# Sparsemax cross-attention block followed by a sine-cosine magnitude feed-forward

A Trainium2 kernel in raw Bass, and a series of changes to it. Each change is traced through the code, then its result is given.

The kernel handles B batches of L rows each (8 and 100 in the check), with 16 heads in DC = 4 groups of G = 4, and writes `out` one batch at a time. Each engine runs its own queue of `one_pass(b)`: the first and last passes are unrolled, and a hardware loop covers those between. A pass scores batch b while it finishes the attention, output projection and feed-forward of batch b - 1 and prepares queries, keys and context for batch b + 1. The tensor queue rotates through two PSUM slots of `work`, the scalar queue empties them, the vector queue finds the sparsemax thresholds and the norms, gpsimd pads the queries and adds the residual bias, and the sync queue loads and stores. Order between the queues comes mainly from named semaphores with running counts; some that only the vector queue uses are cleared between uses.

## The inputs

The reference program's inputs, by name, type and shape:

~~~text
x: float32 [8, 100, 512]
ctx_1024: float32 [8, 722, 512]
L0_xattn_Wq: float32 [512, 512]
L0_xattn_bq: float32 [512]
L0_xattn_Wk: float32 [512, 512]
L0_xattn_bk: float32 [512]
L0_xattn_Wv: float32 [512, 512]
L0_xattn_bv: float32 [512]
L0_xattn_Wo: float32 [512, 512]
L0_xattn_bo: float32 [512]
L0_ffn_theta: float32 [512, 512]
L0_ffn_phi: float32 [512, 512]
L0_ffn_theta_noise: float32 [512, 512]
L0_ffn_phi_noise: float32 [512, 512]
~~~

## The kernel

This version passes the check below.

~~~python
from contextlib import ExitStack
import concourse.bass as bass
from concourse import mybir
F32 = mybir.dt.float32
BF16 = mybir.dt.bfloat16
I32 = mybir.dt.int32
ALU = mybir.AluOpType
ACT = mybir.ActivationFunctionType
AX = mybir.AxisListType.X
P = 128
TWO_PI = 6.283185307179586
TWO_PI_HI = 6.28125
TWO_PI_LO = TWO_PI - TWO_PI_HI
ROUND = 1.5 * 2.0 ** 23
PI_BELOW = 3.1415925
LN_EPS = 1e-5
SUM_TOL = 1e-5
TOP = 40
PIECES = 12
NEWTON_MAX = 28
LOWEST = -3.0e38
class Ring:
    def __init__(self, per_pass):
        self.n, self.per_pass, self.passes = 0, per_pass, 0
    def take(self):
        n = self.n
        self.n += 1
        return n % 2, n, n + self.passes * self.per_pass if self.per_pass else n
def build_kernel(nc, x, ctx_in, Wq, bq, Wk, bk, Wv, bv, Wo, bo, theta, phi, theta_noise, phi_noise, out):
    B, L, D = x.shape
    N = ctx_in.shape[1]
    H = 16
    DH = D // H
    DC = D // P
    G = H // DC
    NC = -(-N // P)
    LAST = N - (NC - 1) * P
    HALF = N // 2
    TH = NC // 2 * L
    SCALE = float(DH) ** -0.5
    NCAND = 8 * PIECES
    cuts = [N * i // PIECES for i in range(PIECES + 1)]
    USES = H + 1 + NC // 2 + 1 + 1 + NC // 2 + 1 + DC
    assert D == DC * P and H == DC * G and N == 2 * HALF and NC % 2 == 0 and USES % 2 == 0
    es = ExitStack()
    with es:
        def sb(name, shape, dt=F32):
            return es.enter_context(nc.sbuf_tensor(name, shape, dt))
        def sem(name):
            return es.enter_context(nc.semaphore(name))
        wq, wk, wv, wo = (sb(n, [P, DC, D]) for n in ("wq", "wk", "wv", "wo"))
        wcos, wsin = sb("wcos", [P, DC, D]), sb("wsin", [P, DC, D])
        ctx_nat = sb("ctx_nat", [P, NC, D])
        ctxT = sb("ctxT", [P, DC, NC * P])
        kT = sb("kT", [P, DC, N])
        v = sb("v", [P, NC, D])
        S = sb("S", [P, H, NC * P])
        pT = sb("pT", [P, G, NC * L])
        qz = sb("qz", [P, DC, G, L])
        q_raw = sb("q_raw", [P, DC, L])
        aT = sb("aT", [P, DC, L])
        xT, x2T = sb("xT", [P, DC, L]), sb("x2T", [P, DC, L])
        ident = sb("ident", [P, P])
        ones = sb("ones", [P, 1])
        bk_c, bq_c, bv_c = sb("bk_c", [P, DC]), sb("bq_c", [P, DC]), sb("bv_c", [P, DC])
        bo_b = sb("bo_b", [L, D])
        xq, xr, xn, x1, x2n, att = (sb(n, [L, D]) for n in ("xq", "xr", "xn", "x1", "x2n", "att"))
        sq = sb("sq", [L, 2, D])
        cand = sb("cand", [L, G, NCAND])
        top = sb("top", [L, G, TOP])
        topz, csum, gk = (sb(n, [L, G, TOP]) for n in ("topz", "csum", "gk"))
        chain0, inv_k = sb("chain0", [L, G, TOP]), sb("inv_k", [L, G, TOP])
        g_max = sb("g_max", [L, G])
        neg_tau = sb("neg_tau", [L, H])
        row_sum = sb("row_sum", [L, H])
        flag = sb("flag", [L, G])
        flag_i = sb("flag_i", [1, G], I32)
        again = sb("again", [P, 32])
        againT = sb("againT", [P, 32])
        again_m = sb("again_m", [P, 1])
        again_i = sb("again_i", [P, 1], I32)
        count, inv_count, total, delta = (sb(n, [L, 1]) for n in ("count", "inv_count", "total", "delta"))
        eps_t = sb("eps_t", [L, 1])
        eps_c = eps_t[:, :]
        scratch = sb("scratch", [L, N], BF16)
        st1, mv1, sd1 = sb("st1", [L, 6]), sb("mv1", [L, 2]), sb("sd1", [L, 2])
        st2, mv2, sd2 = sb("st2", [L, 6]), sb("mv2", [L, 2]), sb("sd2", [L, 2])
        work = es.enter_context(nc.psum_tensor("work", [P, 2, 2, 512], F32))
        tps = es.enter_context(nc.psum_tensor("tps", [P, 2, 512], F32))
        mix_bank = es.enter_context(nc.psum_tensor("mix_bank", [P, 512], F32))
        flag_bank = es.enter_context(nc.psum_tensor("flag_bank", [P, 512], F32))
        mix_ps, flag_ps = mix_bank[:, 0:L], flag_bank[0:1, 0:G]
        in_ctx, in_xq, in_xr = sem("in_ctx"), sem("in_xq"), sem("in_xr")
        in_wk, in_wq, in_wv, in_wo = sem("in_wk"), sem("in_wq"), sem("in_wv"), sem("in_wo")
        in_bias, in_angle = sem("in_bias"), sem("in_angle")
        stored = sem("stored")
        pad_zero, ident0, const_ready, bq_scaled = (sem("pad_zero"), sem("ident0"), sem("const_ready"), sem("bq_scaled"))
        dve_const, angle_step = sem("dve_const"), sem("angle_step")
        angle_ready, ffn_w = sem("angle_ready"), sem("ffn_w")
        work_full = sem("work_full")
        xT_ready, q_raw_ready, qz_ready = (sem(n) for n in ("xT_ready", "q_raw_ready", "qz_ready"))
        ctxT_ready, k_ready, v_ready = sem("ctxT_ready"), sem("k_ready"), sem("v_ready")
        s_ready, tau_ready, relu_done = sem("s_ready"), sem("tau_ready"), sem("relu_done")
        flag_ready, flag_sum, verified = sem("flag_ready"), sem("flag_sum"), sem("verified")
        pT_full, pT_ready, mix_full, mix_read = (sem(n) for n in ("pT_full", "pT_ready", "mix_full", "mix_read"))
        att_ready, x1_ready, res_ready = (sem(n) for n in ("att_ready", "x1_ready", "res_ready"))
        find, tau_step, check_step, fix = sem("find"), sem("tau_step"), sem("check_step"), sem("fix")
        scores_seen = sem("scores_seen")
        ln1_stat, ln1_sd, ln1_step, xn_ready = (sem(n) for n in ("ln1_stat", "ln1_sd", "ln1_step", "xn_ready"))
        ln2_stat, ln2_sd, ln2_step, x2n_ready = (sem(n) for n in ("ln2_stat", "ln2_sd", "ln2_step", "x2n_ready"))
        x2T_ready, sq_ready, sqsum_ready, root_ready, y_ready = (
            sem(n) for n in ("x2T_ready", "sq_ready", "sqsum_ready", "root_ready", "y_ready"))
        block = es.enter_context(nc.Block())
        def passes(eng, one_pass, ring=None):
            one_pass(0, True, False)
            if ring:
                ring.passes = 0
                start = ring.n
            with eng.Fori(1, B - 1) as b:
                if ring:
                    ring.passes = b - 1
                one_pass(b, False, False)
            if ring:
                ring.passes = 0
                assert ring.n - start == ring.per_pass
                ring.n = start + (B - 2) * ring.per_pass
            one_pass(B - 1, False, True)
        @block.sync
        def _(sp):
            def load_ctx(b):
                sp.wait_ge(ctxT_ready, NC // 2 * b)
                src = ctx_in[bass.ds(b, 1), :, :]
                sp.dma_start(ctx_nat[:, 0:NC - 1, :],
                             src[:, 0:(NC - 1) * P, :].rearrange("a (c p) d -> p (a c) d", p=P)).then_inc(in_ctx, 16)
                sp.dma_start(ctx_nat[0:LAST, NC - 1, :],
                             src[:, (NC - 1) * P:N, :].rearrange("a p d -> p (a d)")).then_inc(in_ctx, 16)
            def load_x(buf, b, done):
                sp.dma_start(buf[:, :], x[bass.ds(b, 1), :, :].rearrange("a l d -> l (a d)")).then_inc(done, 16)
            def weight(dst, src, done):
                sp.dma_start(dst, src.rearrange("(c p) n -> p c n", p=P)).then_inc(done, 16)
            load_x(xq, 0, in_xq)
            sp.wait_ge(pad_zero, 1)
            load_ctx(0)
            for dst, src in ((bq_c, bq), (bk_c, bk), (bv_c, bv)):
                sp.dma_start(dst[:, :], src.rearrange("(m p) -> p m", p=P),
                             allow_slow_non_contiguous=True).then_inc(in_bias, 16)
            sp.dma_start(bo_b[:, :], bo.rearrange("(a n) -> a n", a=1).broadcast_to([L, D])).then_inc(in_bias, 16)
            weight(wq[:, :, :], Wq, in_wq)
            weight(wk[:, :, :], Wk, in_wk)
            weight(wcos[:, :, :], theta, in_angle)
            weight(v[:, 0:DC, :], theta_noise, in_angle)
            weight(wsin[:, :, :], phi, in_angle)
            weight(wo[:, :, :], Wo, in_wo)
            weight(wv[:, :, :], Wv, in_wv)
            sp.wait_ge(angle_step, 1)
            weight(v[:, 0:DC, :], phi_noise, in_angle)
            def one_pass(b, first, last):
                if not last:
                    sp.wait_ge(xn_ready, b + 1)
                    load_x(xq, b + 1, in_xq)
                if first:
                    load_x(xr, 0, in_xr)
                else:
                    sp.wait_ge(x1_ready, b)
                    load_x(xr, b, in_xr)
                if not last:
                    load_ctx(b + 1)
                if not first:
                    store(b - 1)
            def store(b):
                sp.wait_ge(y_ready, b + 1)
                sp.dma_start(out[bass.ds(b, 1), :, :].rearrange("a l d -> l (a d)"), att[:, :]).then_inc(stored, 16)
            passes(sp, one_pass)
            store(B - 1)
            sp.wait_ge(stored, 16 * B)
        @block.gpsimd
        def _(pool):
            pool.memset(ctx_nat[64:P, NC - 1, :], 0.0).then_inc(pad_zero, 1)
            pool.wait_ge(pad_zero, 1)
            pool.memset(S[:, :, N:NC * P], 0.0).then_inc(pad_zero, 1)
            pool.wait_ge(pad_zero, 2)
            pool.memset(ident[:, :], 0.0).then_inc(ident0, 1)
            pool.wait_ge(ident0, 1)
            pool.affine_select(out=ident[:, :], in_=ident[:, :], compare_op=ALU.not_equal, fill=1.0,
                               base=0, pattern=[[-1, P]], channel_multiplier=1).then_inc(const_ready, 1)
            pool.wait_ge(const_ready, 1)
            pool.memset(ones[:, :], 1.0).then_inc(const_ready, 1)
            pool.wait_ge(const_ready, 2)
            pool.memset(qz[:, :, :, :], 0.0).then_inc(const_ready, 1)
            pool.wait_ge(const_ready, 3)
            pool.wait_ge(in_bias, 64)
            pool.tensor_scalar(bq_c[:, :], bq_c[:, :], SCALE, None, ALU.mult).then_inc(bq_scaled, 1)
            pool.wait_ge(bq_scaled, 1)
            def pad_q(b):
                pool.wait_ge(q_raw_ready, b + 1)
                for j in range(G):
                    r = slice(DH * j, DH * (j + 1))
                    pool.tensor_tensor(qz[r, :, j, :], q_raw[r, :, :],
                                       bq_c[r, :].rearrange("p (m a) -> p m a", a=1).broadcast_to([DH, DC, L]),
                                       ALU.add).then_inc(qz_ready, 1)
                    pool.wait_ge(qz_ready, G * b + j + 1)
            def residual(b):
                pool.wait_ge(in_xr, 16 * (b + 1))
                pool.tensor_tensor(xr[:, :], xr[:, :], bo_b[:, :], ALU.add).then_inc(res_ready, 1)
                pool.wait_ge(res_ready, b + 1)
            pad_q(0)
            def one_pass(b, first, last):
                if not first:
                    pass
                if not last:
                    residual(b)
                    pad_q(b + 1)
                else:
                    residual(b)
            passes(pool, one_pass)
        @block.tensor
        def _(pe):
            ring = Ring(USES)
            def take():
                return work[:, ring.take()[0], :, :]
            def transpose_x(src, psum):
                for c in range(DC):
                    last = nc.tensor.transpose(psum[:, c * L:(c + 1) * L], src[:, c * P:(c + 1) * P], ident[0:L, 0:L])
                return last
            def project(psum, lhs, w):
                for c in range(DC):
                    last = nc.tensor.matmul(psum, lhs(c), w(c), start=(c == 0), stop=(c == DC - 1))
                return last
            def q_of(b):
                pe.wait_ge(xT_ready, b + 1)
                pe.wait_ge(v_ready, NC // 2 * b)
                buf = take()
                for m in range(DC):
                    last = project(buf[:, 0, m * L:(m + 1) * L],
                                   lambda c: wq[:, c, m * P:(m + 1) * P], lambda c: xT[:, c, :])
                last.then_inc(work_full, 1)
            def transpose_ctx(b, x2T_before):
                pe.wait_ge(in_ctx, 32 * (b + 1))
                for i in range(NC // 2):
                    if i == 0:
                        pe.wait_ge(x2T_ready, x2T_before)
                    elif i == 1:
                        pe.wait_ge(q_raw_ready, b + 1)
                    else:
                        pe.wait_ge(ctxT_ready, NC // 2 * b + i - 1)
                    buf = take()
                    for j in range(2):
                        for c in range(DC):
                            last = nc.tensor.transpose(buf[:, j, c * P:(c + 1) * P],
                                                       ctx_nat[:, 2 * i + j, c * P:(c + 1) * P], ident[:, :])
                    last.then_inc(work_full, 1)
            def k_of(b, m, squares_before):
                if m == 0:
                    pe.wait_ge(ctxT_ready, NC // 2 * (b + 1))
                elif m == 1:
                    pe.wait_ge(sq_ready, squares_before)
                else:
                    pe.wait_ge(k_ready, DC * b + m - 1)
                buf = take()
                for half in range(2):
                    last = project(buf[:, half, 0:HALF], lambda c: wk[:, c, m * P:(m + 1) * P],
                                   lambda c: ctxT[:, c, half * HALF:(half + 1) * HALF])
                last.then_inc(work_full, 1)
            def v_of(b, i, first, last_pass):
                if i == 0:
                    pe.wait_ge(s_ready, H * (b + 1))
                elif i == 1:
                    if not first:
                        pe.wait_ge(att_ready, b)
                    if not last_pass:
                        pe.wait_ge(xT_ready, b + 2)
                else:
                    pe.wait_ge(v_ready, NC // 2 * b + i - 1)
                buf = take()
                for j in range(2):
                    kc = 2 * i + j
                    last = project(buf[:, j, :], lambda c: ctxT[:, c, kc * P:(kc + 1) * P], lambda c: wv[:, c, :])
                last.then_inc(work_full, 1)
            def scores(b, h):
                if h == 0:
                    pe.wait_ge(k_ready, DC * (b + 1))
                elif h >= 2:
                    pe.wait_ge(s_ready, H * b + h - 1)
                buf = take()
                for half in range(2):
                    last = nc.tensor.matmul(buf[0:L, half, 0:HALF], qz[:, h // G, h % G, :],
                                            kT[:, h // G, half * HALF:(half + 1) * HALF], start=True, stop=True)
                last.then_inc(work_full, 1)
            def transpose_p(b, g):
                pe.wait_ge(verified, DC * b + g + 1)
                for i in range(2 * G):
                    h, half = G * g + i // 2, i % 2
                    if i >= 2:
                        pe.wait_ge(pT_ready, 2 * H * b + 2 * G * g + i - 1)
                    for c in range(NC // 2):
                        kc = half * NC // 2 + c
                        last = nc.tensor.transpose(tps[:, half, c * L:(c + 1) * L],
                                                   S[0:L, h, kc * P:(kc + 1) * P], ident[0:L, 0:L])
                    last.then_inc(pT_full, 1)
            def mix(b, g):
                pe.wait_ge(pT_ready, 2 * (H * b + G * (g + 1)))
                pe.wait_ge(mix_read, DC * b + g)
                if g == 0:
                    pe.wait_ge(v_ready, NC // 2 * (b + 1))
                for kc in range(NC):
                    for j in range(G):
                        h = G * g + j
                        last = nc.tensor.matmul(mix_ps[DH * j:DH * (j + 1), :], v[:, kc, DH * h:DH * (h + 1)],
                                                pT[:, j, kc * L:(kc + 1) * L],
                                                start=(kc == 0), stop=(kc == NC - 1))
                last.then_inc(mix_full, 1)
            def sum_flags(b, g):
                pe.wait_ge(flag_ready, DC * b + g + 1)
                nc.tensor.matmul(flag_ps, ones[0:L, :], flag[:, :], start=True, stop=True).then_inc(flag_sum, 1)
            def o_of(b, buf):
                pe.wait_ge(mix_read, DC * (b + 1))
                return project(buf[0:L, 0, :], lambda c: aT[:, c, :], lambda c: wo[:, c, :])
            def xT_of(b, buf):
                pe.wait_ge(xn_ready, b + 1)
                return transpose_x(xn, buf[:, 1, :])
            def x2T_of(b, sem_before, value):
                pe.wait_ge(sem_before, value)
                pe.wait_ge(x2n_ready, b + 1)
                transpose_x(x2n, take()[:, 0, :]).then_inc(work_full, 1)
            def ffn_of(b, sem_before, value):
                pe.wait_ge(sem_before, value)
                pe.wait_ge(x2T_ready, b + 1)
                buf = take()
                project(buf[0:L, 0, :], lambda c: x2T[:, c, :], lambda c: wcos[:, c, :])
                project(buf[0:L, 1, :], lambda c: x2T[:, c, :], lambda c: wsin[:, c, :]).then_inc(work_full, 1)
            pe.wait_ge(const_ready, 3)
            xT_of(0, take()).then_inc(work_full, 1)
            pe.wait_ge(in_wq, 16)
            q_of(0)
            transpose_ctx(0, 0)
            pe.wait_ge(in_wk, 16)
            for m in range(DC):
                k_of(0, m, 0)
            pe.wait_ge(in_wo, 16)
            pe.wait_ge(in_wv, 16)
            def one_pass(b, first, last):
                pe.wait_ge(qz_ready, G * (b + 1))
                for g in range(DC):
                    if not first:
                        transpose_p(b - 1, g)
                        if g == 0:
                            sum_flags(b - 1, DC - 1)
                        mix(b - 1, g)
                    for j in range(G):
                        scores(b, G * g + j)
                pe.wait_ge(s_ready, H * (b + 1) - 1)
                buf = take()
                if not first:
                    end = o_of(b - 1, buf)
                if not last:
                    end = xT_of(b + 1, buf)
                end.then_inc(work_full, 1)
                for i in range(NC // 2):
                    v_of(b, i, first, last)
                sum_flags(b, 0)
                if not first:
                    x2T_of(b - 1, v_ready, NC // 2 * b + 2)
                if not last:
                    q_of(b + 1)
                sum_flags(b, 1)
                if not last:
                    transpose_ctx(b + 1, 0 if first else b)
                if not first:
                    pe.wait_ge(ffn_w, 2)
                    if last:
                        ffn_of(b - 1, v_ready, NC // 2 * (b + 1))
                    else:
                        ffn_of(b - 1, ctxT_ready, NC // 2 * (b + 1) + 2)
                if not last:
                    k_of(b + 1, 0, 0)
                    k_of(b + 1, 1, 0 if first else b)
                sum_flags(b, 2)
                if not last:
                    k_of(b + 1, 2, 0)
                    k_of(b + 1, 3, 0)
            passes(pe, one_pass, ring)
            b = B - 1
            for g in range(DC):
                transpose_p(b, g)
                if g == 0:
                    sum_flags(b, DC - 1)
                mix(b, g)
            pe.wait_ge(x2T_ready, b)
            o_of(b, take()).then_inc(work_full, 1)
            x2T_of(b, sq_ready, b)
            ffn_of(b, att_ready, b + 1)
        @block.scalar
        def _(act):
            ring = Ring(USES)
            def empty():
                slot, n, count_now = ring.take()
                act.wait_ge(work_full, count_now + 1)
                return work[:, slot, :, :]
            def copy(dst, src, **kw):
                return nc.scalar.activation(dst, src, ACT.Copy, **kw)
            def q_of(b):
                copy(q_raw[:, :, :], empty()[:, 0, 0:DC * L].rearrange("p (m l) -> p m l", m=DC),
                     scale=SCALE).then_inc(q_raw_ready, 1)
            def ctxT_of(b, i):
                dst = ctxT[:, :, 2 * i * P:2 * (i + 1) * P].rearrange("p c (j k) -> p j c k", j=2)
                src = empty()
                for j in range(2):
                    last = copy(dst[:, j, :, :], src[:, j, :].rearrange("p (c k) -> p c k", c=DC))
                last.then_inc(ctxT_ready, 1)
            def k_of(b, m):
                nc.scalar.activation(kT[:, m, :].rearrange("p (a n) -> p a n", a=2), empty()[:, :, 0:HALF],
                                     ACT.Identity, bias=bk_c[:, m:m + 1]).then_inc(k_ready, 1)
            def v_of(b, i):
                copy(v[:, 2 * i:2 * i + 2, :], empty()[:, :, :]).then_inc(v_ready, 1)
            def s_of(b, h):
                copy(S[0:L, h, 0:N].rearrange("p (a n) -> p a n", a=2),
                     empty()[0:L, :, 0:HALF]).then_inc(s_ready, 1)
            def relu(b, h):
                if h % G == 0:
                    act.wait_ge(tau_ready, DC * b + h // G + 1)
                nc.scalar.activation(S[0:L, h, 0:N], S[0:L, h, 0:N], ACT.Relu, bias=neg_tau[:, h:h + 1],
                                     accum_out=row_sum[:, h:h + 1]).then_inc(relu_done, 1)
            def pT_of(b, g):
                act.wait_ge(mix_full, DC * b + g)
                for i in range(2 * G):
                    act.wait_ge(pT_full, 2 * H * b + 2 * G * g + i + 1)
                    copy(pT[:, i // 2, i % 2 * TH:(i % 2 + 1) * TH], tps[:, i % 2, 0:TH]).then_inc(pT_ready, 1)
            def mix_of(b, g):
                act.wait_ge(mix_full, DC * b + g + 1)
                nc.scalar.activation(aT[:, g, :], mix_ps, ACT.Identity, bias=bv_c[:, g:g + 1]).then_inc(mix_read, 1)
            def ln_sd(b, mv, sd, stat, done):
                act.wait_ge(stat, b + 1)
                nc.scalar.activation(sd[:, 0:1], mv[:, 1:2], ACT.Sqrt, bias=eps_c).then_inc(done, 1)
            def squares(b):
                nc.scalar.activation(sq[:, :, :], empty()[0:L, :, :], ACT.Square).then_inc(sq_ready, 1)
            def root(b):
                act.wait_ge(sqsum_ready, b + 1)
                nc.scalar.activation(sq[:, 0, :], sq[:, 1, :], ACT.Sqrt).then_inc(root_ready, 1)
            def x2T_of(b):
                copy(x2T[:, :, :], empty()[:, 0, 0:DC * L].rearrange("p (m l) -> p m l", m=DC))\
                    .then_inc(x2T_ready, 1)
            def sines(i, buf):
                act.wait_ge(angle_ready, i + 1)
                nc.scalar.activation(buf[:, :, :], buf[:, :, :], ACT.Sin).then_inc(ffn_w, 1)
            act.wait_ge(dve_const, 3)
            ln_sd(0, mv1, sd1, ln1_stat, ln1_sd)
            copy(xT[:, :, :], empty()[:, 1, 0:DC * L].rearrange("p (m l) -> p m l", m=DC))\
                .then_inc(xT_ready, 1)
            q_of(0)
            for i in range(NC // 2):
                ctxT_of(0, i)
            act.wait_ge(in_bias, 64)
            for m in range(DC):
                k_of(0, m)
            def one_pass(b, first, last):
                for g in range(DC):
                    if not first:
                        pT_of(b - 1, g)
                        mix_of(b - 1, g)
                    for j in range(G):
                        s_of(b, G * g + j)
                        if g == DC - 1:
                            relu(b, j)
                    if g == 1 and not last:
                        ln_sd(b + 1, mv1, sd1, ln1_stat, ln1_sd)
                src = empty()
                if not first:
                    act.wait_ge(stored, 16 * (b - 1))
                    copy(att[:, :], src[0:L, 0, :]).then_inc(att_ready, 1)
                if not last:
                    copy(xT[:, :, :], src[:, 1, 0:DC * L].rearrange("p (m l) -> p m l", m=DC)).then_inc(xT_ready, 1)
                relu(b, G)
                if first:
                    act.wait_ge(angle_step, 9)
                v_of(b, 0)
                relu(b, G + 1)
                v_of(b, 1)
                if first:
                    sines(0, wcos)
                    sines(1, wsin)
                else:
                    ln_sd(b - 1, mv2, sd2, ln2_stat, ln2_sd)
                relu(b, G + 2)
                v_of(b, 2)
                relu(b, G + 3)
                if not first:
                    x2T_of(b - 1)
                relu(b, 2 * G)
                if not last:
                    q_of(b + 1)
                relu(b, 2 * G + 1)
                if not last:
                    ctxT_of(b + 1, 0)
                relu(b, 2 * G + 2)
                if not last:
                    ctxT_of(b + 1, 1)
                relu(b, 2 * G + 3)
                if not last:
                    ctxT_of(b + 1, 2)
                if not first:
                    squares(b - 1)
                for m in range(DC):
                    if not last:
                        k_of(b + 1, m)
                    relu(b, 3 * G + m)
                    if m == 1 and not first:
                        root(b - 1)
            passes(act, one_pass, ring)
            b = B - 1
            for g in range(DC):
                pT_of(b, g)
                mix_of(b, g)
            act.wait_ge(stored, 16 * (B - 1))
            copy(att[:, :], empty()[0:L, 0, :]).then_inc(att_ready, 1)
            ln_sd(b, mv2, sd2, ln2_stat, ln2_sd)
            x2T_of(b)
            squares(b)
            root(b)
        @block.vector
        def _(dve):
            FIND = G + G * (2 * TOP // 8 - 1)
            def layer_norm(b, src, in_wait, stats, mv, sd, dst, stat, sd_done, step, done):
                dve.sem_clear(step)
                in_wait()
                nc.vector.bn_stats(stats[:, :], src[:, :]).then_inc(step, 1)
                dve.wait_ge(step, 1)
                nc.vector.bn_aggr(mv[:, :], stats[:, :]).then_inc(stat, 1)
                dve.wait_ge(sd_done, b + 1)
                nc.vector.reciprocal(sd[:, 1:2], sd[:, 0:1]).then_inc(step, 1)
                dve.wait_ge(step, 2)
                nc.vector.tensor_scalar(dst[:, :], src[:, :], mv[:, 0:1], sd[:, 1:2],
                                        ALU.subtract, ALU.mult).then_inc(done, 1)
            def ln1(b):
                layer_norm(b, xq, lambda: dve.wait_ge(in_xq, 16 * (b + 1)), st1, mv1, sd1, xn,
                           ln1_stat, ln1_sd, ln1_step, xn_ready)
            def thresholds(b, g):
                base = step = 0
                dve.wait_ge(s_ready, H * b + G * (g + 1))
                dve.sem_inc(scores_seen, 1)
                dve.sem_clear(find)
                dve.sem_clear(tau_step)
                for j in range(G):
                    h = G * g + j
                    for i in range(PIECES):
                        last = nc.vector.max(cand[:, j, 8 * i:8 * i + 8], S[0:L, h, cuts[i]:cuts[i + 1]])
                    last.then_inc(find, 1)
                n = G
                for r in range(TOP // 8):
                    for j in range(G):
                        dve.wait_ge(find, base + n - G + j + 1)
                        nc.vector.max(top[:, j, 8 * r:8 * r + 8], cand[:, j, :]).then_inc(find, 1)
                    n += G
                    if r < TOP // 8 - 1:
                        for j in range(G):
                            dve.wait_ge(find, base + n - G + j + 1)
                            nc.vector.match_replace(cand[:, j, :], top[:, j, 8 * r:8 * r + 8], cand[:, j, :],
                                                    LOWEST).then_inc(find, 1)
                        n += G
                assert n == FIND
                dve.wait_ge(find, base + FIND)
                nc.vector.tensor_tensor(topz[:, :, :], top[:, :, :], top[:, :, 0:1].broadcast_to([L, G, TOP]),
                                        ALU.subtract).then_inc(tau_step, 1)
                dve.wait_ge(tau_step, step + 1)
                flat = lambda t: t[:, :, :].rearrange("p g k -> p (g k)")
                nc.vector.tensor_tensor_scan(flat(csum), flat(chain0), flat(topz), 0.0,
                                             ALU.mult, ALU.add).then_inc(tau_step, 1)
                dve.wait_ge(tau_step, step + 2)
                nc.vector.scalar_tensor_tensor(flat(gk), flat(csum), -1.0, flat(inv_k),
                                               ALU.add, ALU.mult).then_inc(tau_step, 1)
                dve.wait_ge(tau_step, step + 3)
                nc.vector.reduce_max(g_max[:, :], gk[:, :, :], AX).then_inc(tau_step, 1)
                dve.wait_ge(tau_step, step + 4)
                nc.vector.scalar_tensor_tensor(neg_tau[:, G * g:G * (g + 1)], g_max[:, :], -1.0, top[:, :, 0],
                                               ALU.mult, ALU.subtract).then_inc(tau_ready, 1)
            def newton(h, n):
                p = S[0:L, h, 0:N]
                nc.vector.tensor_scalar(scratch[:, :], p, 0.0, None, ALU.is_gt, ALU.add,
                                        accum_out=count[:, :]).then_inc(fix, 1)
                dve.wait_ge(fix, n + 1)
                nc.vector.tensor_scalar(scratch[:, :], p, 1.0, None, ALU.mult, ALU.add,
                                        accum_out=total[:, :]).then_inc(fix, 1)
                nc.vector.reciprocal(inv_count[:, :], count[:, :]).then_inc(fix, 1)
                dve.wait_ge(fix, n + 3)
                nc.vector.scalar_tensor_tensor(delta[:, :], total[:, :], -1.0, inv_count[:, :],
                                               ALU.add, ALU.mult).then_inc(fix, 1)
                dve.wait_ge(fix, n + 4)
                nc.vector.tensor_scalar(delta[:, :], delta[:, :], 0.0, None, ALU.max).then_inc(fix, 1)
                dve.wait_ge(fix, n + 5)
                nc.vector.tensor_scalar(p, p, delta[:, :], 0.0, ALU.subtract, ALU.max).then_inc(fix, 1)
                dve.wait_ge(fix, n + 6)
                return n + 6
            def refine(h):
                dve.sem_clear(fix)
                n = newton(h, 0)
                n = newton(h, n)
                nc.vector.tensor_scalar(scratch[:, :], S[0:L, h, 0:N], 1.0, None, ALU.mult, ALU.add,
                                        accum_out=total[:, :]).then_inc(fix, 1)
                dve.wait_ge(fix, n + 1)
                nc.vector.tensor_scalar(again[0:L, 0:1], total[:, :], 1.0 + SUM_TOL, None, ALU.is_gt).then_inc(fix, 1)
                dve.wait_ge(fix, n + 2)
                nc.vector.transpose(againT[:, :], again[:, :]).then_inc(fix, 1)
                dve.wait_ge(fix, n + 3)
                nc.vector.reduce_max(again_m[:, :], againT[:, :], AX).then_inc(fix, 1)
                dve.wait_ge(fix, n + 4)
                nc.vector.tensor_copy(again_i[:, :], again_m[:, :]).then_inc(fix, 1)
                dve.wait_ge(fix, n + 5)
                left = [dve.value_load(again_i[32 * q:32 * q + 1, 0:1], min_val=0, max_val=1) for q in range(P // 32)]
                with dve.If(left[0] + left[1] + left[2] + left[3] > 0):
                    with dve.Fori(0, NEWTON_MAX) as _:
                        dve.sem_clear(fix)
                        newton(h, 0)
            def mark(b, g):
                dve.wait_ge(relu_done, H * b + G * (g + 1))
                nc.vector.tensor_scalar(flag[:, :], row_sum[:, G * g:G * (g + 1)], 1.0 + SUM_TOL, None,
                                        ALU.is_gt).then_inc(flag_ready, 1)
            def settle(b, g):
                dve.sem_clear(check_step)
                dve.wait_ge(flag_sum, DC * b + g + 1)
                nc.vector.tensor_copy(flag_i[:, :], flag_ps).then_inc(check_step, 1)
                dve.wait_ge(check_step, 1)
                for j in range(G):
                    rows_left = dve.value_load(flag_i[0:1, j:j + 1], min_val=0, max_val=L)
                    with dve.If(rows_left > 0):
                        refine(G * g + j)
                dve.sem_inc(verified, 1)
            def check(b, g):
                mark(b, g)
                settle(b, g)
            def tail1(b):
                def x1_of():
                    dve.wait_ge(att_ready, b + 1)
                    dve.wait_ge(res_ready, b + 1)
                    nc.vector.tensor_tensor(x1[:, :], att[:, :], xr[:, :], ALU.add).then_inc(x1_ready, 1)
                    dve.wait_ge(x1_ready, b + 1)
                layer_norm(b, x1, x1_of, st2, mv2, sd2, x2n, ln2_stat, ln2_sd, ln2_step, x2n_ready)
            def tail2(b):
                dve.wait_ge(sq_ready, b + 1)
                nc.vector.tensor_tensor(sq[:, 1, :], sq[:, 0, :], sq[:, 1, :], ALU.add).then_inc(sqsum_ready, 1)
                dve.wait_ge(root_ready, b + 1)
                nc.vector.tensor_tensor(att[:, :], x1[:, :], sq[:, 0, :], ALU.add).then_inc(y_ready, 1)
            def angles(i, w, shift):
                n = [4 * i]
                turns = pT[:, :, :].rearrange("p g n -> p (g n)")[:, 0:DC * D].rearrange("p (c n) -> p c n", c=DC)
                def link(ins):
                    ins.then_inc(angle_step, 1)
                    n[0] += 1
                    dve.wait_ge(angle_step, n[0])
                n[0] = 8 * i
                link(nc.vector.tensor_tensor(w[:, :, :], w[:, :, :], v[:, 0:DC, :], ALU.add))
                link(nc.vector.tensor_scalar(turns, w[:, :, :], shift, 1.0 / TWO_PI, ALU.add, ALU.mult))
                link(nc.vector.tensor_scalar(turns, turns, ROUND, None, ALU.add))
                link(nc.vector.tensor_scalar(turns, turns, ROUND, None, ALU.subtract))
                link(nc.vector.scalar_tensor_tensor(w[:, :, :], turns, -TWO_PI_HI, w[:, :, :], ALU.mult, ALU.add))
                link(nc.vector.scalar_tensor_tensor(w[:, :, :], turns, -TWO_PI_LO, w[:, :, :], ALU.mult, ALU.add))
                link(nc.vector.tensor_scalar(w[:, :, :], w[:, :, :], shift, PI_BELOW, ALU.add, ALU.min))
                link(nc.vector.tensor_scalar(w[:, :, :], w[:, :, :], -PI_BELOW, None, ALU.max))
                dve.sem_inc(angle_ready, 1)
            nc.vector.memset(chain0[:, :, 1:TOP], 1.0)
            nc.vector.memset(chain0[:, :, 0:1], 0.0)
            nc.vector.memset(again[:, :], 0.0)
            for k in range(TOP):
                last = nc.vector.memset(inv_k[:, :, k:k + 1], 1.0 / (k + 1))
            last.then_inc(dve_const, 1)
            nc.vector.memset(eps_c, LN_EPS).then_inc(dve_const, 2)
            dve.wait_ge(dve_const, 3)
            ln1(0)
            dve.wait_ge(in_angle, 48)
            angles(0, wcos, TWO_PI / 4)
            dve.wait_ge(in_angle, 64)
            angles(1, wsin, 0.0)
            def one_pass(b, first, last):
                if not first:
                    check(b - 1, DC - 1)
                thresholds(b, 0)
                if not last:
                    ln1(b + 1)
                thresholds(b, 1)
                check(b, 0)
                thresholds(b, 2)
                if not first:
                    tail1(b - 1)
                check(b, 1)
                thresholds(b, 3)
                check(b, 2)
                if not first:
                    tail2(b - 1)
            passes(dve, one_pass)
            check(B - 1, DC - 1)
            tail1(B - 1)
            tail2(B - 1)
_INS = ["x", "ctx_1024", "L0_xattn_Wq", "L0_xattn_bq", "L0_xattn_Wk", "L0_xattn_bk", "L0_xattn_Wv", "L0_xattn_bv",
        "L0_xattn_Wo", "L0_xattn_bo", "L0_ffn_theta", "L0_ffn_phi", "L0_ffn_theta_noise", "L0_ffn_phi_noise"]
def kernel(**inputs):
    import numpy as np
    import concourse.bacc as bacc
    from concourse.bass_utils import run_bass_kernel_spmd
    nc = bacc.Bacc("TRN2", target_bir_lowering=False, num_devices=1)
    arrays, args = {}, []
    for name in _INS:
        a = np.ascontiguousarray(inputs[name])
        arrays[f"in_{name}"] = a
        args.append(nc.dram_tensor(f"in_{name}", a.shape, mybir.dt.from_np(a.dtype), kind="ExternalInput").ap())
    args.append(nc.dram_tensor("out_y", inputs["x"].shape, F32, kind="ExternalOutput").ap())
    build_kernel(nc, *args)
    r = run_bass_kernel_spmd(nc, [arrays], core_ids=[0])
    return r.results[0]["out_y"]
~~~

## The check

Each version is built for the chip and then run in the instruction-level simulator with its race detector on. The run must end, and the outputs must be finite and agree with the reference within bounds. A version can fail by a data race (a PSUM bank conflict among them), a semaphore race, a deadlock, NaN or inf, wrong values, a read of memory that it has not written, or a refusal by the build. The simulator fills memory that was never written with NaN and refuses most reads of bytes that still belong to an earlier tile.

## Change 1, to the kernel above

~~~diff
--- before.py
+++ after.py
@@ -299,9 +299,10 @@
                     last.then_inc(pT_full, 1)
             def mix(b, g):
                 pe.wait_ge(pT_ready, 2 * (H * b + G * (g + 1)))
-                pe.wait_ge(mix_read, DC * b + g)
                 if g == 0:
                     pe.wait_ge(v_ready, NC // 2 * (b + 1))
+                else:
+                    pe.wait_ge(mix_read, DC * b + g)
                 for kc in range(NC):
                     for j in range(G):
                         h = G * g + j
@@ -465,7 +466,8 @@
                         ln_sd(b + 1, mv1, sd1, ln1_stat, ln1_sd)
                 src = empty()
                 if not first:
-                    act.wait_ge(stored, 16 * (b - 1))
+                    if last:
+                        act.wait_ge(stored, 16 * (b - 1))
                     copy(att[:, :], src[0:L, 0, :]).then_inc(att_ready, 1)
                 if not last:
                     copy(xT[:, :, :], src[:, 1, 0:DC * L].rearrange("p (m l) -> p m l", m=DC)).then_inc(xT_ready, 1)
~~~

The change makes mix wait on mix_read only when g is not 0, and makes the scalar queue's one_pass wait on stored before its copy into att only in the last pass. Two things are to be checked: whether mix at g == 0 writes mix_ps only after the previous batch's mix_of has read it, and whether each looped pass's copy into att follows the end of the store still reading att.

In the tensor queue's pass b, `o_of(b - 1, buf)` waits for `mix_read` at 4b, four increments for each of b batches. `mix(b, 0)` stands after it on that queue, in the next pass or after the passes, and the dropped wait asked for `DC * b + g`, also 4b. So `mix_of(b - 1, 3)` has read `mix_ps` before g == 0 writes it; for b = 0 the old value was 0.

In a looped pass b the copy must come after the reads of `store(b - 2)`, which the sync queue issued at the end of pass b - 1. In pass b that queue then issues `load_x(xq, b + 1, in_xq)`. Both transfers have 100 rows, so both use the same ten DMA engines. The Trainium skill's page "DMA: Bandwidth & Descriptors" states that, within one engine's queue, a completed later descriptor means the earlier ones have finished reading. `ln1(b + 1)` waits for `in_xq` at 16(b + 2), and its `bn_aggr` releases `ln_sd(b + 1, mv1, sd1, ln1_stat, ln1_sd)` on the scalar queue, ahead of the copy. The last pass has no such load and keeps its own wait.

Verdict: it passes the check.

Result: the version passed the check.

## Change 2, to the kernel above

~~~diff
--- before.py
+++ after.py
@@ -93,7 +93,7 @@
         in_ctx, in_xq, in_xr = sem("in_ctx"), sem("in_xq"), sem("in_xr")
         in_wk, in_wq, in_wv, in_wo = sem("in_wk"), sem("in_wq"), sem("in_wv"), sem("in_wo")
         in_bias, in_angle = sem("in_bias"), sem("in_angle")
-        stored = sem("stored")
+        stored, store_seen = sem("stored"), sem("store_seen")
         pad_zero, ident0, const_ready, bq_scaled = (sem("pad_zero"), sem("ident0"), sem("const_ready"), sem("bq_scaled"))
         dve_const, angle_step = sem("dve_const"), sem("angle_step")
         angle_ready, ffn_w = sem("angle_ready"), sem("ffn_w")
@@ -167,6 +167,8 @@
                     load_ctx(b + 1)
                 if not first:
                     store(b - 1)
+                    sp.wait_ge(stored, 16 * b)
+                    sp.sem_inc(store_seen, 1)
             def store(b):
                 sp.wait_ge(y_ready, b + 1)
                 sp.dma_start(out[bass.ds(b, 1), :, :].rearrange("a l d -> l (a d)"), att[:, :]).then_inc(stored, 16)
@@ -299,9 +301,10 @@
                     last.then_inc(pT_full, 1)
             def mix(b, g):
                 pe.wait_ge(pT_ready, 2 * (H * b + G * (g + 1)))
-                pe.wait_ge(mix_read, DC * b + g)
                 if g == 0:
                     pe.wait_ge(v_ready, NC // 2 * (b + 1))
+                else:
+                    pe.wait_ge(mix_read, DC * b + g)
                 for kc in range(NC):
                     for j in range(G):
                         h = G * g + j
@@ -421,7 +424,8 @@
                 nc.scalar.activation(S[0:L, h, 0:N], S[0:L, h, 0:N], ACT.Relu, bias=neg_tau[:, h:h + 1],
                                      accum_out=row_sum[:, h:h + 1]).then_inc(relu_done, 1)
             def pT_of(b, g):
-                act.wait_ge(mix_full, DC * b + g)
+                if g > 0:
+                    act.wait_ge(mix_full, DC * b + g)
                 for i in range(2 * G):
                     act.wait_ge(pT_full, 2 * H * b + 2 * G * g + i + 1)
                     copy(pT[:, i // 2, i % 2 * TH:(i % 2 + 1) * TH], tps[:, i % 2, 0:TH]).then_inc(pT_ready, 1)
~~~

The change makes the sync queue wait on stored and increment store_seen after each in-pass store, and drops mix's mix_read wait and pT_of's mix_full wait at g == 0. Two things are to be checked: whether the g == 0 writes of mix_ps and pT follow the previous batch's last reads of them, and whether the sync queue's wait on stored can always be met without blocking its own prerequisites.

In the tensor queue's pass b, `o_of(b - 1, buf)` waits for `mix_read` at 4b. `mix(b, 0)` comes after it on that queue and had asked for the same 4b, so `mix_of(b - 1, 3)` has read `mix_ps`. The last readers of `pT` in batch b - 1 are the matmuls of `mix(b - 1, 3)`; matmuls complete in program order and the last one brings `mix_full` to 4b. The scalar queue waits for that 4b inside `mix_of(b - 1, 3)`, which stands before `pT_of(b, 0)`. For b = 0 both dropped waits asked for 0. Both g == 0 writes follow the reads.

`store(b - 1)` is the store number b, so its end brings `stored` to 16b, the value of `sp.wait_ge(stored, 16 * b)`. The store already waited for `y_ready` at b, from `tail2(b - 1)`. All loads of pass b stand before the store on the sync queue, so nothing `tail2(b - 1)` needs is held behind the new wait. Only the DMA's own end is awaited, and it needs no later instruction. No queue waits on `store_seen`.

Verdict: it passes the check.

Result: the version passed the check.

## Change 3, to the kernel above

~~~diff
--- before.py
+++ after.py
@@ -465,7 +465,6 @@
                         ln_sd(b + 1, mv1, sd1, ln1_stat, ln1_sd)
                 src = empty()
                 if not first:
-                    act.wait_ge(stored, 16 * (b - 1))
                     copy(att[:, :], src[0:L, 0, :]).then_inc(att_ready, 1)
                 if not last:
                     copy(xT[:, :, :], src[:, 1, 0:DC * L].rearrange("p (m l) -> p m l", m=DC)).then_inc(xT_ready, 1)
@@ -510,7 +509,6 @@
             for g in range(DC):
                 pT_of(b, g)
                 mix_of(b, g)
-            act.wait_ge(stored, 16 * (B - 1))
             copy(att[:, :], empty()[0:L, 0, :]).then_inc(att_ready, 1)
             ln_sd(b, mv2, sd2, ln2_stat, ln2_sd)
             x2T_of(b)
~~~

The change removes both of the scalar queue's waits on stored, the one in one_pass and the one after the passes, each of which stood before a copy into att. Two things are to be checked: whether every in-pass copy into att follows the end of the earlier store that reads att, and whether the copy into att after the passes follows the end of the store for batch B - 2.

In a looped pass b the sync queue issues `load_x(xq, b + 1, in_xq)` after `store(b - 2)`. Both move 100 rows on the same ten engines of one queue, where a later completed descriptor means earlier reads are done. `ln1(b + 1)` waits for that load and releases `ln_sd(b + 1, mv1, sd1, ln1_stat, ln1_sd)`, which the scalar queue passes before its copy. The looped copies are ordered by this path.

The last pass, b = 7, skips both steps: `if not last:` guards the load of `xq`, and `if g == 1 and not last:` guards `ln_sd`. `store(5)` is the sync queue's last instruction of pass 6. Its next DMA is the load of `xr`, behind `sp.wait_ge(x1_ready, b)`, and that count comes from `tail1(6)`, which waits for `att_ready` from this very copy. So nothing the scalar queue has waited for shows that `store(5)` has read `att`, and `copy(att[:, :], src[0:L, 0, :])` may overwrite it.

The copy after the passes is equally unordered against `store(6)`, but it comes later on the scalar queue.

Verdict: it fails with a data race.

Result: the version failed with a data race.

~~~text
RaceCondition: Single-core race (core 0)
WRITE(att) without proper synchronization with prior op READ(att) that updates stored to 96, but this WRITE only waited on stored >= 0. The prior op is SDMA packets on HWDGE queue of SP (qSPDynamicHW) engines 0,1,2,3,4,5,6,7,8,9 (#48 on engine 0).
Prior Instruction I-115 :  SP DMACopy out=[dt.float32@out_y_set:R[SP_tmp_113][[512, 100], [1, 512]], R64[SP_bcreg1_lo:SP_bcreg1_hi]] in=[dt.float32@att_set:[[512, 100], [1, 512]], R64[SP_bcreg1_lo:SP_bcreg1_hi]] queue=qSPDynamicHW mode=Copy oob_is_err=True cce_op=AluOpType.bypass single_packet=False ant_dge_precooked=True  update:S[stored]+=16
[cut]
~~~

## Change 4, on top of change 2

~~~diff
--- before.py
+++ after.py
@@ -301,10 +301,9 @@
                     last.then_inc(pT_full, 1)
             def mix(b, g):
                 pe.wait_ge(pT_ready, 2 * (H * b + G * (g + 1)))
+                pe.wait_ge(mix_read, DC * b + g)
                 if g == 0:
                     pe.wait_ge(v_ready, NC // 2 * (b + 1))
-                else:
-                    pe.wait_ge(mix_read, DC * b + g)
                 for kc in range(NC):
                     for j in range(G):
                         h = G * g + j
@@ -469,7 +468,8 @@
                         ln_sd(b + 1, mv1, sd1, ln1_stat, ln1_sd)
                 src = empty()
                 if not first:
-                    act.wait_ge(stored, 16 * (b - 1))
+                    if last:
+                        act.wait_ge(stored, 16 * (b - 1))
                     copy(att[:, :], src[0:L, 0, :]).then_inc(att_ready, 1)
                 if not last:
                     copy(xT[:, :, :], src[:, 1, 0:DC * L].rearrange("p (m l) -> p m l", m=DC)).then_inc(xT_ready, 1)
~~~

The change restores mix's wait on mix_read for every g and limits the in-pass scalar wait on stored, before the copy into att, to the last pass. Two things are to be checked: whether each looped pass's copy into att is ordered after the completion of the earlier store that reads att, and whether mix's wait on mix_read at g == 0 can always be met when the tensor queue reaches it.

In the version it starts from, the sync queue executes `sp.wait_ge(stored, 16 * b)` after each in-pass store. In pass b - 1 that store is `store(b - 2)` and the wait is for 16(b - 1), its full count. Only then does the queue enter pass b and issue `load_x(xq, b + 1, in_xq)`. The vector queue's `ln1(b + 1)` waits for `in_xq` at 16(b + 2), and its `bn_aggr` raises `ln1_stat` to b + 2. The scalar queue waits for b + 2 in `ln_sd(b + 1, mv1, sd1, ln1_stat, ln1_sd)` at g == 1, before the copy. So `store(b - 2)` has ended when a looped copy writes `att`; pass 1 has no earlier store. The last pass loads no `xq`, and there `if last:` keeps the direct wait, for 96.

`mix(b, 0)` asks for `mix_read` at 4b. On the tensor queue `o_of(b - 1, buf)` of pass b stands before it and waited for 4b already; the count is never cleared, so the restored wait is met on arrival. For b = 0 it asks for 0. No new circle can form.

Verdict: it passes the check.

Result: the version passed the check.

## Change 5, to the kernel above

~~~diff
--- before.py
+++ after.py
@@ -510,7 +510,6 @@
             for g in range(DC):
                 pT_of(b, g)
                 mix_of(b, g)
-            act.wait_ge(stored, 16 * (B - 1))
             copy(att[:, :], empty()[0:L, 0, :]).then_inc(att_ready, 1)
             ln_sd(b, mv2, sd2, ln2_stat, ln2_sd)
             x2T_of(b)
@@ -520,27 +519,24 @@
         def _(dve):
             FIND = G + G * (2 * TOP // 8 - 1)
             def layer_norm(b, src, in_wait, stats, mv, sd, dst, stat, sd_done, step, done):
-                dve.sem_clear(step)
                 in_wait()
                 nc.vector.bn_stats(stats[:, :], src[:, :]).then_inc(step, 1)
-                dve.wait_ge(step, 1)
+                dve.wait_ge(step, 2 * b + 1)
                 nc.vector.bn_aggr(mv[:, :], stats[:, :]).then_inc(stat, 1)
                 dve.wait_ge(sd_done, b + 1)
                 nc.vector.reciprocal(sd[:, 1:2], sd[:, 0:1]).then_inc(step, 1)
-                dve.wait_ge(step, 2)
+                dve.wait_ge(step, 2 * b + 2)
                 nc.vector.tensor_scalar(dst[:, :], src[:, :], mv[:, 0:1], sd[:, 1:2],
                                         ALU.subtract, ALU.mult).then_inc(done, 1)
             def ln1(b):
                 layer_norm(b, xq, lambda: dve.wait_ge(in_xq, 16 * (b + 1)), st1, mv1, sd1, xn,
                            ln1_stat, ln1_sd, ln1_step, xn_ready)
             def thresholds(b, g):
-                base = step = 0
-                dve.wait_ge(s_ready, H * b + G * (g + 1))
-                dve.sem_inc(scores_seen, 1)
-                dve.sem_clear(find)
-                dve.sem_clear(tau_step)
+                base = (DC * b + g) * FIND
+                step = (DC * b + g) * 4
                 for j in range(G):
                     h = G * g + j
+                    dve.wait_ge(s_ready, H * b + h + 1)
                     for i in range(PIECES):
                         last = nc.vector.max(cand[:, j, 8 * i:8 * i + 8], S[0:L, h, cuts[i]:cuts[i + 1]])
                     last.then_inc(find, 1)
~~~

The change removes the scalar wait on stored after the passes, replaces the clearing of find, tau_step and the layer_norm step semaphores with running counts, drops scores_seen, and waits on s_ready per head in thresholds. Two things are to be checked: whether the running wait values equal the increments made by that point in every pass, and whether the final copy into att follows the end of the last in-pass store.

Each call of `thresholds` adds to `find` four increments from the pieces, 20 from five rounds of `max` and 16 from four rounds of `match_replace`: 40, which is `FIND`. Its index is 4b + g, so `base = (DC * b + g) * FIND` equals all earlier increments. `tau_step` gains four per call, matching `step = (DC * b + g) * 4`. Each `layer_norm` adds two to its `step`, and batches come in order, so 2b + 1 and 2b + 2 are exact. The per-head wait for `H * b + h + 1` covers the head being read. These counts hold.

On the scalar queue the final `copy(att[:, :], empty()[0:L, 0, :])` now has behind it no wait on `stored` beyond the last pass's, for 16(B - 2) = 96, which covers stores 0 to 5. `store(6)` is issued in the sync queue's last pass after `y_ready` reaches 7, and its end makes 112. The next DMA on that queue is `store(7)`, which needs `y_ready` at 8, reached only after this copy. `empty()` waits for a tensor result, which says nothing about that DMA. The copy may overwrite `att` while `store(6)` reads it.

Verdict: it fails with a data race.

Result: the version failed with a data race.

~~~text
RaceCondition: Single-core race (core 0)
WRITE(att) without proper synchronization with prior op READ(att) that updates stored to 112, but this WRITE only waited on stored >= 96. The prior op is SDMA packets on HWDGE queue of SP (qSPDynamicHW) engines 0,1,2,3,4,5,6,7,8,9 (#50 on engine 0).
Prior Instruction I-121 :  SP DMACopy wait:S[y_ready]>=7 out=[dt.float32@out_y_set+307200:[[512, 100], [1, 512]]] in=[dt.float32@att_set:[[512, 100], [1, 512]]] queue=qSPDynamicHW mode=Copy oob_is_err=True cce_op=AluOpType.bypass single_packet=False ant_dge_precooked=True  update:S[stored]+=16
Current Instruction I-2295 : ACT Activation wait:S[work_full]>=240 out=[dt.float32@att_set:[[512, 100], [1, 512]]] in=[dt.float32@work_set+1024:[[2048, 100], [1, 512]], 0, 1, 0] func=ActivationFunctionType.Copy  update:S[att_ready]++1
~~~

## Change 6, to the kernel above

~~~diff
--- before.py
+++ after.py
@@ -40,6 +40,7 @@
     SCALE = float(DH) ** -0.5
     NCAND = 8 * PIECES
     cuts = [N * i // PIECES for i in range(PIECES + 1)]
+    rows = [P] * (NC - 1) + [LAST]
     USES = H + 1 + NC // 2 + 1 + 1 + NC // 2 + 1 + DC
     assert D == DC * P and H == DC * G and N == 2 * HALF and NC % 2 == 0 and USES % 2 == 0
     es = ExitStack()
@@ -54,7 +55,7 @@
         ctxT = sb("ctxT", [P, DC, NC * P])
         kT = sb("kT", [P, DC, N])
         v = sb("v", [P, NC, D])
-        S = sb("S", [P, H, NC * P])
+        S = sb("S", [P, H, N])
         pT = sb("pT", [P, G, NC * L])
         qz = sb("qz", [P, DC, G, L])
         q_raw = sb("q_raw", [P, DC, L])
@@ -86,10 +87,9 @@
         st1, mv1, sd1 = sb("st1", [L, 6]), sb("mv1", [L, 2]), sb("sd1", [L, 2])
         st2, mv2, sd2 = sb("st2", [L, 6]), sb("mv2", [L, 2]), sb("sd2", [L, 2])
         work = es.enter_context(nc.psum_tensor("work", [P, 2, 2, 512], F32))
-        tps = es.enter_context(nc.psum_tensor("tps", [P, 2, 512], F32))
-        mix_bank = es.enter_context(nc.psum_tensor("mix_bank", [P, 512], F32))
-        flag_bank = es.enter_context(nc.psum_tensor("flag_bank", [P, 512], F32))
-        mix_ps, flag_ps = mix_bank[:, 0:L], flag_bank[0:1, 0:G]
+        tps = es.enter_context(nc.psum_tensor("tps", [P, 2, 2, 512], F32))
+        mix_ps = tps[:, 1, 0, 400:400 + L]
+        flag_ps = tps[0:1, 0, 0, 500:500 + G]
         in_ctx, in_xq, in_xr = sem("in_ctx"), sem("in_xq"), sem("in_xr")
         in_wk, in_wq, in_wv, in_wo = sem("in_wk"), sem("in_wq"), sem("in_wv"), sem("in_wo")
         in_bias, in_angle = sem("in_bias"), sem("in_angle")
@@ -177,8 +177,6 @@
         def _(pool):
             pool.memset(ctx_nat[64:P, NC - 1, :], 0.0).then_inc(pad_zero, 1)
             pool.wait_ge(pad_zero, 1)
-            pool.memset(S[:, :, N:NC * P], 0.0).then_inc(pad_zero, 1)
-            pool.wait_ge(pad_zero, 2)
             pool.memset(ident[:, :], 0.0).then_inc(ident0, 1)
             pool.wait_ge(ident0, 1)
             pool.affine_select(out=ident[:, :], in_=ident[:, :], compare_op=ALU.not_equal, fill=1.0,
@@ -288,25 +286,24 @@
                 last.then_inc(work_full, 1)
             def transpose_p(b, g):
                 pe.wait_ge(verified, DC * b + g + 1)
-                for i in range(2 * G):
-                    h, half = G * g + i // 2, i % 2
-                    if i >= 2:
-                        pe.wait_ge(pT_ready, 2 * H * b + 2 * G * g + i - 1)
-                    for c in range(NC // 2):
-                        kc = half * NC // 2 + c
-                        last = nc.tensor.transpose(tps[:, half, c * L:(c + 1) * L],
-                                                   S[0:L, h, kc * P:(kc + 1) * P], ident[0:L, 0:L])
+                for j in range(G):
+                    h = G * g + j
+                    if j >= 2:
+                        pe.wait_ge(pT_ready, H * b + h - 1)
+                    for kc in range(NC):
+                        buf = tps[0:rows[kc], j % 2, kc // (NC // 2), kc % (NC // 2) * L:(kc % (NC // 2) + 1) * L]
+                        last = nc.tensor.transpose(buf, S[0:L, h, kc * P:kc * P + rows[kc]], ident[0:L, 0:L])
                     last.then_inc(pT_full, 1)
             def mix(b, g):
-                pe.wait_ge(pT_ready, 2 * (H * b + G * (g + 1)))
+                pe.wait_ge(pT_ready, H * b + G * (g + 1))
                 pe.wait_ge(mix_read, DC * b + g)
                 if g == 0:
                     pe.wait_ge(v_ready, NC // 2 * (b + 1))
                 for kc in range(NC):
                     for j in range(G):
                         h = G * g + j
-                        last = nc.tensor.matmul(mix_ps[DH * j:DH * (j + 1), :], v[:, kc, DH * h:DH * (h + 1)],
-                                                pT[:, j, kc * L:(kc + 1) * L],
+                        last = nc.tensor.matmul(mix_ps[DH * j:DH * (j + 1), :], v[0:rows[kc], kc, DH * h:DH * (h + 1)],
+                                                pT[0:rows[kc], j, kc * L:(kc + 1) * L],
                                                 start=(kc == 0), stop=(kc == NC - 1))
                 last.then_inc(mix_full, 1)
             def sum_flags(b, g):
@@ -413,18 +410,23 @@
             def v_of(b, i):
                 copy(v[:, 2 * i:2 * i + 2, :], empty()[:, :, :]).then_inc(v_ready, 1)
             def s_of(b, h):
-                copy(S[0:L, h, 0:N].rearrange("p (a n) -> p a n", a=2),
+                copy(S[0:L, h, :].rearrange("p (a n) -> p a n", a=2),
                      empty()[0:L, :, 0:HALF]).then_inc(s_ready, 1)
             def relu(b, h):
                 if h % G == 0:
                     act.wait_ge(tau_ready, DC * b + h // G + 1)
-                nc.scalar.activation(S[0:L, h, 0:N], S[0:L, h, 0:N], ACT.Relu, bias=neg_tau[:, h:h + 1],
+                nc.scalar.activation(S[0:L, h, :], S[0:L, h, :], ACT.Relu, bias=neg_tau[:, h:h + 1],
                                      accum_out=row_sum[:, h:h + 1]).then_inc(relu_done, 1)
             def pT_of(b, g):
                 act.wait_ge(mix_full, DC * b + g)
-                for i in range(2 * G):
-                    act.wait_ge(pT_full, 2 * H * b + 2 * G * g + i + 1)
-                    copy(pT[:, i // 2, i % 2 * TH:(i % 2 + 1) * TH], tps[:, i % 2, 0:TH]).then_inc(pT_ready, 1)
+                for j in range(G):
+                    act.wait_ge(pT_full, H * b + G * g + j + 1)
+                    src = tps[:, j % 2, :, 0:TH]
+                    dst = pT[:, j, :].rearrange("p (a n) -> p a n", a=2)
+                    FULL = TH - L
+                    copy(dst[:, :, 0:FULL], src[:, :, 0:FULL])
+                    copy(pT[:, j, FULL:TH], src[:, 0, FULL:TH])
+                    copy(pT[0:LAST, j, TH + FULL:2 * TH], src[0:LAST, 1, FULL:TH]).then_inc(pT_ready, 1)
             def mix_of(b, g):
                 act.wait_ge(mix_full, DC * b + g + 1)
                 nc.scalar.activation(aT[:, g, :], mix_ps, ACT.Identity, bias=bv_c[:, g:g + 1]).then_inc(mix_read, 1)
@@ -465,7 +467,6 @@
                         ln_sd(b + 1, mv1, sd1, ln1_stat, ln1_sd)
                 src = empty()
                 if not first:
-                    act.wait_ge(stored, 16 * (b - 1))
                     copy(att[:, :], src[0:L, 0, :]).then_inc(att_ready, 1)
                 if not last:
                     copy(xT[:, :, :], src[:, 1, 0:DC * L].rearrange("p (m l) -> p m l", m=DC)).then_inc(xT_ready, 1)
@@ -510,7 +511,6 @@
             for g in range(DC):
                 pT_of(b, g)
                 mix_of(b, g)
-            act.wait_ge(stored, 16 * (B - 1))
             copy(att[:, :], empty()[0:L, 0, :]).then_inc(att_ready, 1)
             ln_sd(b, mv2, sd2, ln2_stat, ln2_sd)
             x2T_of(b)
~~~

The change trims S to N columns, transposes P by whole heads with a partial last chunk, moves mix_ps and flag_ps into tps, and removes the scalar waits on stored. Two things are to be checked: whether accesses to mix_ps and flag_ps stay ordered against the transposes and copies that share their tps banks, and whether each copy into att follows the end of the store still reading att.

`flag_ps` is now `tps[0:1, 0, 0, 500:500 + G]`, in the 2 KiB bank where `transpose_p` puts the first three chunks of even heads. In pass 0 `sum_flags(0, 2)` waits for `flag_ready` at 3, from `mark(0, 2)`. `settle(0, 2)` then reads the bank with `nc.vector.tensor_copy(flag_i[:, :], flag_ps)`. Meanwhile the tensor queue goes through two more `k_of` groups and `qz_ready` at 8, which need nothing after `mark(0, 2)` on the vector queue. In pass 1 the first transpose of `transpose_p(0, 0)` waits only for `verified` at 1, given by `settle(0, 0)`. It may write the bank while the vector engine reads partition 0. The Trainium skill's page "PSUM — Partial Sum Buffer" makes that a collision in one bank and quadrant even on disjoint columns.

For `att`, looped copies follow the older store through the `xq` load and `ln_sd(b + 1, mv1, sd1, ln1_stat, ln1_sd)`. The last pass has neither, so its copy is unordered against `store(5)`, and the final copy against `store(6)`. Those races arise from pass 7 on; the bank conflict is met in pass 1.

Verdict: it fails with a data race.

Result: the version failed with a data race.

~~~text
PsumBankConflict: PSUM bank conflict (core 0): PE WRITE(tps) and the earlier DVE READ(tps) both use PSUM bank 4, partitions 0-31, and nothing orders them: the earlier instruction is DVE instruction #430 and engine PE is only synchronized with DVE instructions through #429. Two engines may not access one 2048-byte PSUM bank within the same 32-partition quadrant at the same time, reads included and whether or not their bytes overlap (here partitions 0-0 on DVE and 0-127 on PE): the bank is one single-ported RAM per partition and the hardware does not arbitrate. On trn2 the NEFF runs to completion and NRT reports TRAINIUM_NC_ERROR_TYPE_PSUM_COLLISION (NRT_EXEC_COMPLETED_WITH_ERR, code 1004), a colliding read can return corrupted data and a colliding Activation or DVE write is mostly dropped; measured for every pairing of a PE write, an Activation read or write and a DVE read or write in one block, clean across quadrants and across banks. Order the two with a semaphore wait, or put them on different banks. (neuron-cc's scheduler fences such pairs, in a pass concourse does not run; Tile serializes the accesses to each PSUM bank.)
[cut]
~~~
